# A change to a kernel

A Trainium2 kernel in raw Bass. Each change is traced through the code before it is run; then its result is given, and at the end why.

## The inputs

From the reference program:

~~~python
kernel_name = 'mk_recurrent_d1_jaxref_r8_4167d1'
~~~

The reference program's inputs, by name, type and shape:

~~~text
L0_attn_x: float32 [2, 1024, 128]
L0_attn_W_qkv: float32 [4, 128, 3072]
L0_attn_W_r: float32 [4, 128, 1024]
L0_attn_W_o: float32 [4, 1024, 128]
L0_attn_u: float32 [16, 64]
L0_attn_v: float32 [16, 64]
L0_attn_ln1_g: float32 [4, 128]
L0_attn_ln1_b: float32 [4, 128]
L0_attn_W_ff1: float32 [4, 128, 512]
L0_attn_b_ff1: float32 [4, 512]
L0_attn_W_ff2: float32 [4, 512, 128]
L0_attn_b_ff2: float32 [4, 128]
L0_attn_ln2_g: float32 [4, 128]
L0_attn_ln2_b: float32 [4, 128]
L0_ffn_w_router: float32 [8, 128]
L0_ffn_w_up: float32 [8, 512, 128]
L0_ffn_b_up: float32 [8, 512]
L0_ffn_w_down: float32 [8, 128, 512]
L0_ffn_b_down: float32 [8, 128]
~~~

## The kernel

This version passes the check below. Parts that the changes do not touch are left out, as marked.

~~~python
from contextlib import ExitStack
import concourse.bass as bass
from concourse import mybir
LAYERS, BATCH, SEQ, D, HEADS, DH, FF = 4, 2, 1024, 128, 16, 64, 512
EXPERTS, UP = 8, 512
PAIRS = HEADS // 2
# ... lines 7 to 16 stand in the diff
    f32r = mybir.dt.float32r
    ALU = mybir.AluOpType
    ACT = mybir.ActivationFunctionType
    AX = mybir.AxisListType.X
    SCALE = DH ** -0.5
    EPS = 1e-5
    ctx = ExitStack()
    with ctx:
        def sb(name, shape, dt=f32):
            return ctx.enter_context(nc.sbuf_tensor(name, shape, dt))
        def sem(name):
            return ctx.enter_context(nc.semaphore(name))
# ... lines 29 to 32 left out
        c_dram = nc.dram_tensor("c_scratch", [HEADS, 2, SEQ], f32).ap()
        rowsum_dram = nc.dram_tensor("rowsum_scratch", [PAIRS, 2, SEQ], f32).ap()
# ... lines 35 to 40 left out
        hT = sb("hT", [D, SEQ])
        h_hi = sb("h_hi", [D, SEQ], f32r)
        h_lo = sb("h_lo", [D, SEQ], f32r)
        big = sb("big", [128, 8 * SEQ])
# ... lines 45 to 50 left out
        q1 = sb("q1", [128, 2, 2, SEQ], f32r)
        q2 = sb("q2", [128, 2, 2, SEQ], f32r)
        k1 = sb("k1", [128, 2, 2, SEQ], f32r)
        k2 = sb("k2", [128, 2, 2, SEQ], f32r)
        qm = sb("qm", [128, 2, SEQ], f32r)
        kq_hi = sb("kq_hi", [128, 2, SEQ], f32r)
        kq_lo = sb("kq_lo", [128, 2, SEQ], f32r)
        v_slot = sb("v_slot", [128, 2, KT, 128])
# ... lines 59 to 65 stand in the diff
        rc_hi = sb("rc_hi", [128, 128], f32r)
        rc_lo = sb("rc_lo", [128, 128], f32r)
        rrow = sb("rrow", [2 * HEADS, SEQ], f32r)
# ... lines 69 to 71 left out
        rs_l = sb("rs_l", [128, 4])
# ... lines 73 to 80 stand in the diff
        lg = sb("lg", [128, 16, EXPERTS])
        w_rt = sb("w_rt", [D, EXPERTS])
        tie = sb("tie", [128, EXPERTS, EXPERTS])
        rt1 = sb("rt1", [128, 16, EXPERTS])
# ... lines 85 to 91 stand in the diff
        xT = flat_acc[:, 0:SEQ]
        yT = flat_probs[:, 0:SEQ].rearrange("p (t n) -> p t n", n=128)
        xn = big[:, 0:TOK]
        gacc = big[:, TOK:2 * TOK]
        gate_b = [big[:, TOK * (2 + i):TOK * (3 + i)] for i in range(2)]
# ... lines 97 to 104 left out
        bank = [ctx.enter_context(nc.psum_tensor(f"bank{i}", [128, HALF], f32)) for i in range(4)]
        mxp = ctx.enter_context(nc.psum_tensor("mxp", [128, 2, HALF], f32))
        pv = ctx.enter_context(nc.psum_tensor("pv", [128, HALF], f32))
        pj = ctx.enter_context(nc.psum_tensor("pj", [128, HALF], f32))
        acc_bank = [pv, pj]
        consts = sem("consts_loaded")
        ready0 = sem("constants_ready")
        seeded = sem("semaphores_seeded")
        x_in = sem("x_loaded")
        ln_t, ln_var, ln_rs, ln_y, ln_b, ln_out = (sem(s) for s in (
            "ln_transposed", "ln_variance", "ln_rstd", "ln_normalised", "ln_back", "ln_out"))
        dve_chain, act_chain = sem("dve_chain"), sem("act_chain")
        xn_out = sem("xn_stored")
        lg_done, route_ln, route_ex, route_g, route_tr, route_cp, route_out = (sem(s) for s in (
            "logits", "route_sub", "route_exp", "route_gates", "route_transposed", "route_copied", "route_stored"))
        e_in = [sem("expert_loaded0"), sem("expert_loaded1")]
# ... lines 121 to 135 stand in the diff
        add_done = [sem("sum_added0"), sem("sum_added1")]
        pv_ev, sum_mm, sum_cp, sum_out = sem("pv_evacuated"), sem("sum_mm"), sem("sum_copied"), sem("sums_stored")
        rc_in, rc_chain, rc_done, rrow_in = sem("sums_loaded"), sem("rc_chain"), sem("rc_done"), sem("rc_rows")
# ... lines 139 to 146 stand in the diff
        @block.sync
        def _(sp):
            for s, k in SEEDS:
                sp.sem_inc(s, k)
            sp.sem_inc(seeded, 1)
# ... lines 152 to 155 left out
            sp.dma_start(st_rT, a["rT"]).then_inc(consts, 16)
# ... lines 157 to 166 left out
            with sp.Fori(0, EXPERTS // 2) as ep:
                for s in range(2):
# ... lines 169 to 173 left out
                    sp.dma_start(gate_b[s], route_dram[bass.ds(e, 1), :].broadcast_to([128, TOK])).then_inc(e_in[s], 16)
# ... lines 175 to 179 left out
            def load_w(m, l, p):
                sp.wait_ge(w_split, m + 1)
                sp.wait_ge(seeded, 1)
                sp.dma_start(w_raw[:, 0:2, :], a["W_qkv"][l, :, 0:2 * SEQ].rearrange(
                    "d (t a n) -> d t a n", t=2, n=128)[:, :, p, :]).then_inc(wraw_in, 16)
# ... lines 185 to 208 stand in the diff
            def m_rows(m, s, half):
                sp.wait_ge(m_split, 2 * m + half + 1)
                for h in range(2):
# ... lines 212 to 266 stand in the diff
                    sp.dma_start(raw(rrow[0:HEADS, :]), raw(rc_hi[:, :])).then_inc(rrow_in, 16)
                    sp.dma_start(raw(rrow[HEADS:2 * HEADS, :]), raw(rc_lo[:, :])).then_inc(rrow_in, 16)
                sp.wait_ge(ln_out, 4 * b * LAYERS + 4 * LAYERS + 4)
                sp.dma_start(st_wv, a["xT"].rearrange("d (b n) -> d b n", b=BATCH)[:, b, :]).then_inc(fin_in, 16)
                sp.dma_start(st_wk, g_dram[b]).then_inc(fin_in, 16)
                sp.wait_ge(fin_done, 2 * b + 4)
                sp.dma_start(out_t.rearrange("d (b n) -> d b n", b=BATCH)[:, b, :], st_t0).then_inc(res_out, 16)
            sp.wait_ge(res_out, BATCH * 16 + 16)
        @block.tensor
        def _(pe):
            def ln(H, half):
                for i in range(4):
                    t = half * 4 + i
                    last = nc.tensor.transpose(mxp[:, half, i * 128:(i + 1) * 128], xT[:, t * 128:(t + 1) * 128], ident[:, :])
                last.then_inc(ln_t, 1)
            def ln_back(H, half):
                pe.wait_ge(ln_y, H + 1)
                for i in range(4):
                    last = nc.tensor.transpose(mxp[:, half, i * 128:(i + 1) * 128], yT[:, half * 4 + i, :], ident[:, :])
# ... lines 286 to 302 left out
            for t in range(16):
                last = nc.tensor.transpose(bank[t // 4][0:EXPERTS, (t % 4) * 128:(t % 4 + 1) * 128], lg[:, t, :], ident[:, :])
# ... lines 305 to 307 left out
            with pe.Fori(0, EXPERTS // 2) as ep:
                for s in range(2):
# ... lines 310 to 315 left out
                    def down(tc):
                        pe.wait_ge(mo_acc, e * 4 + tc + 7)
                        pe.wait_ge(gelu_done, (e * 4 + tc) * 4 + 8)
                        for f in range(4):
                            last = nc.tensor.matmul(acc_bank[tc % 2][:, :], e_dn[s][:, f, :], e_h[tc % 2][:, f, :],
                                                    start=(f == 0), stop=(f == 3))
                        last.then_inc(down_done, 1)
                    pe.wait_ge(e_in[s], ep * 64 + 64)
                    up(0)
                    for tc in range(4):
# ... lines 326 to 334 stand in the diff
                ops = [(w_hi, w, h_hi), (w_hi, w, h_lo), (w_lo, w, h_hi)]
                if kind == "k":
                    ops += [(w_hi, 2, r_hi), (w_hi, 2, r_lo), (w_lo, 2, r_hi)]
                for j, (wt, k, x) in enumerate(ops):
                    last = nc.tensor.matmul(pj[:, :], wt[:, k, :], x[:, cols], start=(j == 0), stop=(j == len(ops) - 1))
# ... lines 340 to 358 stand in the diff
                                 start=False, stop=True).then_inc(st_done, 1)
            def sums(n, half):
                for h in range(2):
# ... lines 362 to 387 stand in the diff
                        pe.wait_ge(pv_ev, 2 * n + half + 1)
                    if step == 0:
# ... lines 390 to 424 stand in the diff
                            pe.wait_ge(v_ev, 16 * g + i - 3)
                        b_i = (i + 2) % 4
                        if i in (2, 3):
# ... lines 428 to 434 stand in the diff
                        max_tile(n0, 0, t)
                        t += 1
# ... lines 437 to 450 stand in the diff
                        if i < 2 * PAIRS:
                            if i >= 4:
                                pe.wait_ge(vec_norm, 2 * PAIRS * g + i - 3)
                            nc.tensor.matmul(bank[i % 4][:, :], sel[:, i // 2, :], rrow[:, (i % 2) * HALF:(i % 2 + 1) * HALF],
                                             start=True, stop=True).then_inc(bc_mm, 1)
                        if i >= 3:
                            o = i - 3
                            pe.wait_ge(vec_norm, 2 * PAIRS * g + o + 1)
                            last = nc.tensor.matmul(acc_bank[o % 2][:, :], w_o[:, o // 2, :],
                                                    vecT[:, o // 2, (o % 2) * HALF:(o % 2 + 1) * HALF],
# ... lines 461 to 467 left out
                    for half in range(2):
                        ln_back(H + half, half)
                        pe.wait_ge(ln_out, H + half + 1)
                        hs = slice(half * HALF, (half + 1) * HALF)
# ... lines 472 to 488 left out
        def _(act):
# ... lines 490 to 510 left out
            with act.Fori(0, EXPERTS // 2) as ep:
                for s in range(2):
                    e = ep * 2 + s
                    act.wait_ge(e_in[s], ep * 64 + 64)
                    for tc in range(4):
                        act.wait_ge(down_done, e * 4 + tc + 1)
                        for f in range(4):
                            act.wait_ge(up_done, (e * 4 + tc) * 4 + f + 1)
                            nc.scalar.activation(e_h[tc % 2][:, f, :], bank[f][:, :], ACT.Gelu,
                                                 bias=bias_e[:, s, f:f + 1]).then_inc(gelu_done, 1)
            act.wait_ge(mo_acc, 4 * EXPERTS + 8)
# ... lines 522 to 550 stand in the diff
                    act.wait_ge(sum_out, 32 * n + 1)
                nc.scalar.activation(srow[:, half * HALF:(half + 1) * HALF], pj[:, :], ACT.Copy).then_inc(sum_cp, 1)
            with act.Fori(0, BATCH) as b:
                with act.Fori(0, LAYERS) as l:
                    g = b * LAYERS + l
# ... lines 556 to 570 stand in the diff
                        if i >= 4 and c == 0:
                            act.wait_ge(v_out[t % 2], 64 * g + 16 * (t // 2))
                        nc.scalar.activation((st_t0, st_t1)[t % 2][:, c * HALF:(c + 1) * HALF], bank[(i + 2) % 4][:, :],
                                             ACT.Copy).then_inc(v_ev, 1)
# ... lines 575 to 585 stand in the diff
                        ln(H + half, half, None)
                    for half in range(2):
                        hs = slice(half * HALF, (half + 1) * HALF)
                        ln_finish(H + half, half, hT[:, hs], par[:, 0:1], par[:, 1:2])
                        for f in range(4):
                            act.wait_ge(f1_mm, 8 * g + 4 * half + f + 1)
                            nc.scalar.activation(hid[:, f, hs], bank[f][:, :], ACT.Relu, bias=par[:, 5 + f:6 + f])\
                                .then_inc(f1_act, 1)
                    for half in range(2):
                        hs = slice(half * HALF, (half + 1) * HALF)
# ... lines 596 to 599 left out
                    for half in range(2):
                        hs = slice(half * HALF, (half + 1) * HALF)
                        ln_finish(H + 2 + half, half, hT[:, hs], par[:, 2:3], par[:, 3:4])
        @block.vector
        def _(dve):
# ... lines 605 to 667 left out
            with dve.Fori(0, EXPERTS // 2) as ep:
                for s in range(2):
                    e = ep * 2 + s
                    dve.wait_ge(e_in[s], ep * 64 + 64)
                    for tc in range(4):
# ... lines 673 to 675 left out
                        nc.vector.scalar_tensor_tensor(e_tmp, acc_bank[tc % 2][:, :], bias_e[:, s, 4:5], gate_b[s][:, ts],
                                                       op0=ALU.add, op1=ALU.mult).then_inc(wc_chain, 1)
                        dve.wait_ge(wc_chain, e * 4 + tc + RC + 1)
                        nc.vector.tensor_tensor(gacc[:, ts], gacc[:, ts], e_tmp, ALU.add).then_inc(mo_acc, 1)
            dve.wait_ge(sig, 1)
            nc.vector.tensor_tensor(gacc, gacc, gate_b[0], ALU.mult).then_inc(gfin, 1)
            WC0 = RC + 4 * EXPERTS
            def lo_half(m, i):
                kq, c = i // 2, i % 2
                cs = slice(c * HALF, (c + 1) * HALF)
                dve.wait_ge(hi_done, 4 * m + i + 1)
# ... lines 687 to 715 stand in the diff
                        nc.vector.tensor_copy(ac, pr).then_inc(add_done[0], 1)
# ... lines 717 to 752 stand in the diff
                    nc.vector.tensor_copy(rc_hi[:, :], rc[:, :]).then_inc(rc_chain, 1)
                    dve.wait_ge(rc_chain, 2 * g + 2)
                    nc.vector.tensor_tensor(rc_lo[:, :], rc[:, :], rc_hi[:, :].bitcast(f32), ALU.subtract).then_inc(rc_done, 1)
                    dve.wait_ge(pv_ev, 2 * (n0 + PAIRS) + 1)
                    for i in range(2 * PAIRS):
                        v = vecT[:, i // 2, (i % 2) * HALF:(i % 2 + 1) * HALF]
                        dve.wait_ge(bc_mm, 2 * PAIRS * g + i + 1)
# ... lines 760 to 766 stand in the diff
                            ln(4 * g + 4 + 2 * k + half, half, None)
                dve.wait_ge(ln_out, 4 * b * LAYERS + 4 * LAYERS + 4)
                dve.wait_ge(fin_in, b * 32 + 32)
                nc.vector.tensor_tensor(st_t0, hT[:, :], st_wk, ALU.mult).then_inc(fin_done, 1)
                dve.wait_ge(fin_done, 2 * b + 3)
                nc.vector.tensor_tensor(st_t0, st_t0, st_wv, ALU.add).then_inc(fin_done, 1)
        @block.gpsimd
        def _(pool):
            pool.wait_ge(seeded, 1)
            pool.wait_ge(ready0, 3)
            def split_w(m):
                pool.wait_ge(wraw_in, 32 * m + 32)
                pool.wait_ge(proj, 4 * m + 1)
                nc.gpsimd.tensor_tensor(w_hi[:, :, :], w_raw[:, :, :], zeros[:, 0:384].rearrange("p (a n) -> p a n", a=3),
                                        ALU.add).then_inc(split_chain, 1)
# ... lines 782 to 792 stand in the diff
                        nc.gpsimd.tensor_tensor(ac, pr, zeros[:, :], ALU.add).then_inc(add_done[1], 1)
                    else:
                        pool.wait_ge(add_done[1], 16 * n + step + 2)
                        nc.gpsimd.tensor_tensor(ac, ac, pr, ALU.add).then_inc(add_done[1], 1)
                    if split2 and step == SPLIT_AT:
                        split_w(n + 2)
            with pool.Fori(0, BATCH) as b:
                with pool.Fori(0, LAYERS) as l:
# ... lines 801 to 811 stand in the diff
    ang = pos[:, None] * freq[None, :].astype(np.float32)
    return np.ascontiguousarray(np.concatenate([np.sin(ang), np.cos(ang)], axis=-1).T.astype(np.float32))
def kernel(**inputs):
# ... lines 815 to 820 left out
    sel = np.zeros((2 * HEADS, PAIRS, 128), np.float32)
# ... lines 822 to 851 left out
~~~

## The check

Each version is built for the chip and then run in the instruction-level simulator with its race detector on. The run must end, and the outputs must be finite and agree with the reference within bounds. A version can fail by a data race, a semaphore race, a deadlock, NaN or inf, wrong values, a read of memory that it has not written, or a refusal by the build. The simulator fills memory that was never written with NaN and refuses most reads of bytes that still belong to an earlier tile.

## Change 1, to the kernel above

~~~diff
--- before.py
+++ after.py
@@ -7,10 +7,13 @@
 KT = SEQ // 128
 HALF = 512
 TOK = BATCH * SEQ
-MX_TILES = 16
+MX_TILES = 32
 PROJ = [("k", 0), ("k", 1), ("q", 0), ("q", 1)]
-MX_AT = [0, 0, 0, 0, 0, 0, 1, 2, 1, 2, 1, 2, 1, 2, 2, 2]
-SPLIT_AT = 6
+PROJ_AT = {6: 0, 7: 1, 11: 2, 13: 3}
+MX_AT = [0, 0, 0, 2, 3, 2, 3, 2, 3, 2, 3, 2, 3, 2, 3, 2]
+SPLIT_AT = 3
+EXP0 = 64
+TAIL_AT = 1
 SUM_AT = 9
 def build(nc, a, out_t):
     f32 = mybir.dt.float32
@@ -59,7 +62,8 @@
         w_raw = sb("w_raw", [D, 3, 128])
         w_hi = sb("w_hi", [D, 3, 128], f32r)
         w_lo = sb("w_lo", [D, 3, 128], f32r)
-        mx = sb("mx", [128, 2, 2, 4])
+        mx = sb("mx", [128, 2, 2, 4, 2])
+        mx_all = sb("mx_all", [128, 2, 2, 4])
         m_hl = sb("m_hl", [128, 2, 2, 2, 4], f32r)
         srow = sb("srow", [128, SEQ])
         rc = sb("rc", [128, 128])
@@ -73,8 +77,7 @@
         rs_y = sb("rs_y", [128, 4])
         rs_t = sb("rs_t", [128, 3, 4])
         rstd = sb("rstd", [128, 4])
-        c_hi = sb("c_hi", [HEADS, SEQ], f32r)
-        c_lo = sb("c_lo", [HEADS, SEQ], f32r)
+        c_hl = sb("c_hl", [HEADS, 2, SEQ], f32r)
         wku = sb("wku", [D, HEADS])
         wrv = sb("wrv", [D, HEADS])
         bias_e = sb("bias_e", [128, 2, 5])
@@ -85,7 +88,7 @@
         rt2 = sb("rt2", [128, 16, EXPERTS])
         rt3 = sb("rt3", [128, 16])
         vecT = big[:, :].rearrange("p (a n) -> p a n", a=PAIRS)
-        st_wv, st_wk, st_wr, st_rT, st_u, st_v, st_t0, st_t1 = (big[:, SEQ * i:SEQ * (i + 1)] for i in range(8))
+        st_wv, st_rT, st_t0, st_t1, st_wk, st_wr, st_u, st_v = (big[:, SEQ * i:SEQ * (i + 1)] for i in range(8))
         hid = big[:, 0:4 * SEQ].rearrange("p (f n) -> p f n", f=4)
         flat_acc = acc[:, :, :, :].rearrange("p a b n -> p (a b n)")
         flat_probs = probs[:, :, :].rearrange("p a n -> p (a n)")
@@ -121,15 +124,15 @@
         up_done, gelu_done, down_done, mo_acc = (sem(s) for s in ("up_done", "gelu_done", "down_done", "expert_added"))
         sig, gfin, g_out = sem("sigmoid_done"), sem("gate_final"), sem("gate_stored")
         h_in = sem("h_loaded")
-        layer_in, weights_in = sem("stage_a_loaded"), sem("layer_weights_loaded")
+        cw_in, layer_in, weights_in = sem("c_weights_loaded"), sem("stage_a_loaded"), sem("layer_weights_loaded")
         hh_done, hl_done = sem("h_hi_done"), sem("h_lo_done")
         wc_done, wc_chain = sem("c_weights_done"), sem("c_weights_chain")
         c_mm, c_hi_done, c_lo_done, c_out = sem("c_mm"), sem("c_hi_done"), sem("c_lo_done"), sem("c_stored")
         v_mm, v_ev, v_out = sem("v_mm"), sem("v_evacuated"), [sem("v_stored0"), sem("v_stored1")]
         wraw_in, w_split, proj = sem("w_raw_loaded"), sem("w_split"), sem("projected")
         hi_done, lo_done = sem("proj_hi_done"), sem("proj_lo_done")
-        dup_k, dup_q, v_in = sem("k_tiles_written"), sem("q_tiles_written"), sem("v_slot_loaded")
-        m_chain, split_chain = sem("m_hi_done"), sem("w_hi_done")
+        max_tiles, score_tiles, v_in = sem("max_tiles_written"), sem("score_tiles_written"), sem("v_slot_loaded")
+        m_chain, split_chain = sem("m_chain"), sem("w_hi_done")
         mx_mm, mx_red, m_split = sem("max_tile"), sem("max_reduced"), sem("max_split")
         m_row = [sem("m_rows0"), sem("m_rows1")]
         st_done, exp_done, pv_done = sem("scores"), sem("exps"), sem("pv_step")
@@ -139,8 +142,9 @@
         bc_mm, vec_norm, op_done, x1_done = sem("rc_broadcast"), sem("vec_normalised"), sem("out_projected"), sem("residual_done")
         f1_mm, f1_act, f2_mm, x2_done = sem("ff1_mm"), sem("ff1_act"), sem("ff2_mm"), sem("ff2_out")
         fin_in, fin_mul, fin_done, res_out = sem("final_loaded"), sem("final_mul"), sem("final_done"), sem("result_stored")
-        SEEDS = [(exp_done, 4), (pv_done, 2), (add_done[0], 2), (add_done[1], 2), (sum_cp, 1), (pv_ev, 1),
-                 (sum_mm, 3), (sum_out, 1), (dup_k, 1), (dup_q, 1), (mx_mm, 1), (mx_red, 1),
+        SEEDS = [(exp_done, EXP0 + 4), (pv_done, 2), (add_done[0], 2), (add_done[1], 2), (sum_cp, 1), (pv_ev, 1),
+                 (sum_mm, 3), (sum_out, 1), (max_tiles, 1), (score_tiles, 1), (mx_mm, 1), (mx_red, 2),
+                 (st_done, 1), (op_done, 1),
                  (proj, 1), (w_split, 1), (m_row[0], 1), (m_row[1], 1),
                  (mo_acc, 8), (gelu_done, 4), (down_done, 2), (fin_done, 2), (res_out, 16)]
         block = ctx.enter_context(nc.Block())
@@ -185,24 +189,23 @@
                 sp.dma_start(w_raw[:, 2, :], a["W_r"][l].rearrange("d (a n) -> d a n", n=128)[:, p, :]).then_inc(wraw_in, 16)
             def raw(x):
                 return x.bitcast(f32)
-            def k_tiles(m, p, s):
-                sp.wait_ge(lo_done, 4 * m + 2)
-                sp.wait_ge(sum_mm, 2 * m + 1)
+            def tiles(m, s, c_rows, v_free=None):
+                sp.wait_ge(lo_done, 4 * m + 4)
+                sp.wait_ge(mx_mm, 32 * m + 1)
                 for h in range(2):
-                    hi, lo = (raw(x[64 * h:64 * h + 64, 0, :]) for x in (kq_hi, kq_lo))
-                    sp.dma_start(raw(k1[0:64, s, h, :]), hi).then_inc(dup_k, 16)
-                    sp.dma_start(raw(k1[64:128, s, h, :]), lo).then_inc(dup_k, 16)
-                    sp.dma_start(raw(k2[0:64, s, h, :]), hi).then_inc(dup_k, 16)
-                    sp.dma_start(raw(k2[64:66, s, h, :]), c_dram[2 * p + h]).then_inc(dup_k, 16)
-            def q_tiles(m, s):
-                sp.wait_ge(lo_done, 4 * m + 4)
-                sp.wait_ge(mx_mm, 16 * m + 1)
+                    hs = slice(64 * h, 64 * h + 64)
+                    sp.dma_start(raw(k2[0:64, s, h, :]), raw(kq_hi[hs, 0, :])).then_inc(max_tiles, 16)
+                    sp.dma_start(raw(qm[0:64, h, :]), raw(kq_hi[hs, 1, :])).then_inc(max_tiles, 16)
+                    c_rows(h)
+                if v_free is not None:
+                    sp.wait_ge(pv_done, v_free)
                 for h in range(2):
-                    hi, lo = (raw(x[64 * h:64 * h + 64, 1, :]) for x in (kq_hi, kq_lo))
-                    sp.dma_start(raw(qm[0:64, h, :]), hi).then_inc(dup_q, 16)
-                    sp.dma_start(raw(q1[0:64, s, h, :]), hi).then_inc(dup_q, 16)
-                    sp.dma_start(raw(q1[64:128, s, h, :]), hi).then_inc(dup_q, 16)
-                    sp.dma_start(raw(q2[0:64, s, h, :]), lo).then_inc(dup_q, 16)
+                    hs = slice(64 * h, 64 * h + 64)
+                    sp.dma_start(raw(k1[0:64, s, h, :]), raw(kq_hi[hs, 0, :])).then_inc(score_tiles, 16)
+                    sp.dma_start(raw(k1[64:128, s, h, :]), raw(kq_lo[hs, 0, :])).then_inc(score_tiles, 16)
+                    sp.dma_start(raw(q1[0:64, s, h, :]), raw(kq_hi[hs, 1, :])).then_inc(score_tiles, 16)
+                    sp.dma_start(raw(q1[64:128, s, h, :]), raw(kq_hi[hs, 1, :])).then_inc(score_tiles, 16)
+                    sp.dma_start(raw(q2[0:64, s, h, :]), raw(kq_lo[hs, 1, :])).then_inc(score_tiles, 16)
             def load_v(g, m, p, s):
                 sp.dma_start(v_slot[:, s, :, :], v_dram.rearrange(
                     "t k (a n) -> k t a n", n=128)[:, :, p, :]).then_inc(v_in, 16)
@@ -212,55 +215,71 @@
                     for i in range(2):
                         sp.dma_start(raw(q2[66 + i:67 + i, s, h, half * HALF:(half + 1) * HALF]),
                                      raw(m_hl[:, half, h, i, :])).then_inc(m_row[half], 16)
-            def unit(g, l, p, s, prep, split2):
+            def store_sums(n, p):
+                sp.wait_ge(sum_cp, 2 * n + 3)
+                sp.wait_ge(seeded, 1)
+                for h in range(2):
+                    sp.dma_start(rowsum_dram.rearrange("a h n -> h a n")[h, p, :], srow[64 * h:64 * h + 1, :]).then_inc(sum_out, 16)
+            def unit(g, l, p, s, prev=True, proj2=True, nxt=True):
                 n = g * PAIRS + p
-                if split2:
+                if proj2:
                     load_w(n + 2, l, p + 2)
-                if prep:
-                    k_tiles(n + 1, p + 1, 1 - s)
-                    q_tiles(n + 1, 1 - s)
+                if nxt:
+                    sp.wait_ge(st_done, 32 * n + 1)
+                    tiles(n + 1, 1 - s, lambda h: sp.dma_start(
+                        raw(k2[64:66, 1 - s, h, :]), c_dram[2 * p + 2 + h]).then_inc(max_tiles, 16), 16 * n + 2)
                     load_v(g, n + 1, p + 1, 1 - s)
+                if prev:
+                    store_sums(n - 1, p - 1)
+                if nxt:
                     m_rows(n + 1, 1 - s, 0)
                     m_rows(n + 1, 1 - s, 1)
-                sp.wait_ge(sum_cp, 2 * n + 3)
-                for h in range(2):
-                    sp.dma_start(rowsum_dram.rearrange("a h n -> h a n")[h, p, :], srow[64 * h:64 * h + 1, :]).then_inc(sum_out, 16)
             with sp.Fori(0, BATCH) as b:
                 sp.wait_ge(res_out, 16 * b + 16)
                 sp.wait_ge(fin_done, 2 * b + 2)
                 sp.dma_start(hT[:, :], xn_dram[b]).then_inc(h_in, 16)
                 with sp.Fori(0, LAYERS) as l:
                     g = b * LAYERS + l
+                    load_w(g * PAIRS, l, 0)
+                    sp.wait_ge(op_done, 2 * g + 1)
+                    sp.dma_start(st_wk, a["W_qkv"][l, :, SEQ:2 * SEQ]).then_inc(cw_in, 16)
+                    sp.dma_start(st_u, a["u"].broadcast_to([128, SEQ])).then_inc(cw_in, 16)
+                    sp.dma_start(st_wr, a["W_r"][l]).then_inc(cw_in, 16)
+                    sp.dma_start(st_v, a["v"].broadcast_to([128, SEQ])).then_inc(cw_in, 16)
                     sp.wait_ge(ln_out, 4 * g + 4)
-                    load_w(g * PAIRS, l, 0)
-                    sp.dma_start(st_wk, a["W_qkv"][l, :, SEQ:2 * SEQ]).then_inc(layer_in, 16)
-                    sp.dma_start(st_wr, a["W_r"][l]).then_inc(layer_in, 16)
-                    sp.dma_start(st_u, a["u"].broadcast_to([128, SEQ])).then_inc(layer_in, 16)
-                    sp.dma_start(st_v, a["v"].broadcast_to([128, SEQ])).then_inc(layer_in, 16)
+                    sp.wait_ge(seeded, 1)
                     sp.dma_start(st_rT, a["rT"]).then_inc(layer_in, 16)
                     sp.dma_start(st_wv, a["W_qkv"][l, :, 2 * SEQ:3 * SEQ]).then_inc(layer_in, 16)
+                    load_w(g * PAIRS + 1, l, 1)
                     sp.dma_start(w_o[:, :, :], a["W_o"][l].rearrange("(a p) d -> p a d", p=128)).then_inc(weights_in, 16)
                     sp.dma_start(w_f1[:, :], a["W_ff1"][l]).then_inc(weights_in, 16)
                     sp.dma_start(w_f2[:, :, :], a["W_ff2"][l].rearrange("(c p) d -> p c d", p=128)).then_inc(weights_in, 16)
                     sp.dma_start(par[:, :], a["par"][l]).then_inc(weights_in, 16)
-                    load_w(g * PAIRS + 1, l, 1)
                     sp.wait_ge(c_lo_done, 2 * g + 2)
                     sp.wait_ge(c_hi_done, 2 * g + 2)
-                    sp.dma_start(c_dram[:, 0, :], raw(c_hi[:, :])).then_inc(c_out, 16)
-                    sp.dma_start(c_dram[:, 1, :], raw(c_lo[:, :])).then_inc(c_out, 16)
+                    def first_c(h):
+                        sp.dma_start(raw(k2[64:66, 0, h, :]), raw(c_hl[h:h + 1, :, :])).then_inc(max_tiles, 16)
+                    tiles(g * PAIRS, 0, first_c)
+                    sp.dma_start(c_dram[:, 0, :], raw(c_hl[:, 0, :])).then_inc(c_out, 16)
+                    sp.dma_start(c_dram[:, 1, :], raw(c_hl[:, 1, :])).then_inc(c_out, 16)
                     sp.wait_ge(c_out, 32 * g + 32)
-                    k_tiles(g * PAIRS, 0, 0)
-                    q_tiles(g * PAIRS, 0)
                     m_rows(g * PAIRS, 0, 0)
                     for i in range(2):
                         sp.wait_ge(v_out[i], 64 * g + 64)
                     load_v(g, g * PAIRS, 0, 0)
                     m_rows(g * PAIRS, 0, 1)
-                    with sp.Fori(0, PAIRS // 2 - 1) as j:
-                        unit(g, l, j * 2, 0, True, True)
-                        unit(g, l, j * 2 + 1, 1, True, True)
-                    unit(g, l, PAIRS - 2, 0, True, False)
-                    unit(g, l, PAIRS - 1, 1, False, False)
+                    with sp.Fori(0, 1) as p:
+                        unit(g, l, p, 0, prev=False)
+                    with sp.Fori(0, 2) as j:
+                        unit(g, l, j * 2 + 1, 1)
+                        unit(g, l, j * 2 + 2, 0)
+                    with sp.Fori(5, 6) as p:
+                        unit(g, l, p, 1)
+                    with sp.Fori(6, 7) as p:
+                        unit(g, l, p, 0, proj2=False)
+                    with sp.Fori(7, 8) as p:
+                        unit(g, l, p, 1, proj2=False, nxt=False)
+                    store_sums(g * PAIRS + 7, 7)
                     sp.wait_ge(sum_out, 32 * PAIRS * (g + 1) + 1)
                     sp.dma_start(rc[:, :], rowsum_dram.rearrange("a h (c n) -> (a h c) n", n=128)).then_inc(rc_in, 16)
                     sp.wait_ge(rc_done, g + 1)
@@ -326,9 +345,9 @@
                         if tc < 3:
                             up(tc + 1)
                         down(tc)
-            def project(m, i):
+            def project(m, i, after=(1, 2, 3)):
                 kind, c = PROJ[i]
-                if i:
+                if i in after:
                     pe.wait_ge(lo_done, 4 * m + i)
                 cols = slice(c * HALF, (c + 1) * HALF)
                 w = 1 if kind == "k" else 0
@@ -340,19 +359,18 @@
                 last.then_inc(proj, 1)
             def max_tile(m, s, t):
                 if t == 0:
-                    pe.wait_ge(dup_k, 128 * m + 129)
-                    pe.wait_ge(dup_q, 128 * m + 129)
-                half, h, j = t // 8, t // 4 % 2, t % 4
-                pe.wait_ge(mx_red, 16 * m + t + 1)
+                    pe.wait_ge(max_tiles, 96 * m + 97)
+                half, h, j, c = t // 16, t // 8 % 2, t // 2 % 4, t % 2
+                pe.wait_ge(mx_red, 32 * m + t + 1)
                 w = qm[0:66, h, half * HALF:(half + 1) * HALF].rearrange("p (q j) -> p j q", j=4)[:, j, :]
-                for c in range(2):
-                    last = nc.tensor.matmul(mxp[:, c, :], w, k2[0:66, s, h, c * HALF:(c + 1) * HALF], start=True, stop=True)
-                last.then_inc(mx_mm, 1)
+                nc.tensor.matmul(mxp[:, c, :], w, k2[0:66, s, h, c * HALF:(c + 1) * HALF],
+                                 start=True, stop=True).then_inc(mx_mm, 1)
             def scores(n, s, i):
                 half, kt, h = i // 16, i // 2 % 8, i % 2
                 if i % 16 == 0:
                     pe.wait_ge(m_row[half], 64 * n + 65)
-                pe.wait_ge(exp_done, 32 * n + i + 1)
+                    pe.wait_ge(score_tiles, 160 * n + 161)
+                pe.wait_ge(exp_done, EXP0 + 32 * n + i + 1)
                 ks, qs = slice(kt * 128, (kt + 1) * 128), slice(half * HALF, (half + 1) * HALF)
                 nc.tensor.matmul(bank[i % 4][:, :], k1[:, s, h, ks], q1[:, s, h, qs], start=True, stop=False)
                 nc.tensor.matmul(bank[i % 4][:, :], k2[0:68, s, h, ks], q2[0:68, s, h, qs],
@@ -362,26 +380,30 @@
                     pe.wait_ge(add_done[h], 16 * n + 8 * half + 10)
                     last = nc.tensor.matmul(pj[64 * h:64 * h + 64, :], ones[:, :], acc[:, half, h, :], start=True, stop=True)
                 last.then_inc(sum_mm, 1)
-            def unit(g, p, s, prep):
+            def unit(g, p, s, prev=True, proj2=True, nxt=True):
                 n = g * PAIRS + p
                 t = 0
                 for step in range(16):
                     half, kt = step // 8, step % 8
-                    if prep and step == 0:
-                        pe.wait_ge(w_split, n + 3)
-                        pe.wait_ge(sum_cp, 2 * n + 1)
-                    if prep and step < 4:
-                        project(n + 1, step)
-                    if prep and MX_AT[step] > 1:
+                    tiles = MX_AT[step] if nxt else 0
+                    if proj2 and step in PROJ_AT:
+                        i = PROJ_AT[step]
+                        if i == 0:
+                            pe.wait_ge(w_split, n + 4)
+                            pe.wait_ge(sum_cp, 2 * n + 1)
+                        if i == 2:
+                            pe.wait_ge(sum_cp, 2 * n + 2)
+                        project(n + 2, i, after=(1, 3))
+                    if tiles > 0:
                         max_tile(n + 1, 1 - s, t)
                         t += 1
                     if step < 15:
                         scores(n, s, 2 * step + 2)
                         scores(n, s, 2 * step + 3)
-                    elif prep:
+                    elif nxt:
                         scores(n + 1, 1 - s, 0)
                         scores(n + 1, 1 - s, 1)
-                    if prep and MX_AT[step] > 0:
+                    if tiles > 1:
                         max_tile(n + 1, 1 - s, t)
                         t += 1
                     if kt == 0:
@@ -390,35 +412,41 @@
                         pe.wait_ge(v_in, 16 * n + 16)
                     for h in range(2):
                         i = 2 * step + h
-                        pe.wait_ge(exp_done, 32 * n + i + 5)
+                        pe.wait_ge(exp_done, EXP0 + 32 * n + i + 5)
                         last = nc.tensor.matmul(pv[64 * h:64 * h + 64, :], v_slot[:, s, kt, 64 * h:64 * h + 64],
                                                 probs[:, i % 4, :], start=(kt == 0), stop=(kt == 7))
                     last.then_inc(pv_done, 1)
+                    if tiles > 2:
+                        max_tile(n + 1, 1 - s, t)
+                        t += 1
+                    if prev and step == TAIL_AT:
+                        if nxt:
+                            pe.wait_ge(lo_done, 4 * n + 8)
+                        pe.wait_ge(sum_cp, 2 * n)
+                        sums(n - 1, 1)
                     if step == SUM_AT:
-                        if prep:
-                            pe.wait_ge(lo_done, 4 * n + 8)
+                        if proj2:
+                            pe.wait_ge(lo_done, 4 * n + 10)
                         pe.wait_ge(sum_cp, 2 * n + 1)
                         sums(n, 0)
-                pe.wait_ge(sum_cp, 2 * n + 2)
-                sums(n, 1)
             with pe.Fori(0, BATCH) as b:
                 with pe.Fori(0, LAYERS) as l:
                     g = b * LAYERS + l
                     n0 = g * PAIRS
                     pe.wait_ge(ln_out, 4 * g + 4)
-                    pe.wait_ge(hh_done, g + 1)
-                    pe.wait_ge(hl_done, g + 1)
                     pe.wait_ge(w_split, n0 + 2)
                     for i in range(4):
+                        if i < 2:
+                            pe.wait_ge(hh_done, 2 * g + i + 1)
+                            pe.wait_ge(hl_done, 2 * g + i + 1)
                         project(n0, i)
-                        if i == 1:
-                            pe.wait_ge(wc_done, g + 1)
-                            for half in range(2):
-                                hs = slice(half * HALF, (half + 1) * HALF)
-                                nc.tensor.matmul(bank[half][0:HEADS, :], wku[:, :], hT[:, hs], start=True, stop=False)
-                                nc.tensor.matmul(bank[half][0:HEADS, :], wrv[:, :], st_rT[:, hs], start=False, stop=True)\
-                                    .then_inc(c_mm, 1)
-                    pe.wait_ge(layer_in, 96 * g + 96)
+                    pe.wait_ge(layer_in, 32 * g + 32)
+                    pe.wait_ge(wc_done, g + 1)
+                    for half in range(2):
+                        hs = slice(half * HALF, (half + 1) * HALF)
+                        nc.tensor.matmul(bank[half][0:HEADS, :], wku[:, :], hT[:, hs], start=True, stop=False)
+                        nc.tensor.matmul(bank[half][0:HEADS, :], wrv[:, :], st_rT[:, hs], start=False, stop=True)\
+                            .then_inc(c_mm, 1)
                     t = 0
                     for i in range(16):
                         if i >= 4:
@@ -428,7 +456,15 @@
                             pe.wait_ge(c_lo_done, 2 * g + i - 1)
                         nc.tensor.matmul(bank[b_i][:, :], hT[:, (i // 2) * 128:(i // 2 + 1) * 128],
                                          st_wv[:, (i % 2) * HALF:(i % 2 + 1) * HALF], start=True, stop=True).then_inc(v_mm, 1)
-                        if i >= 6:
+                        if i >= 7:
+                            for _ in range(2):
+                                max_tile(n0, 0, t)
+                                t += 1
+                    pe.wait_ge(w_split, n0 + 3)
+                    for i in range(4):
+                        pe.wait_ge(lo_done, 4 * (n0 + 1) + i)
+                        project(n0 + 1, i, after=())
+                        if t < MX_TILES:
                             max_tile(n0, 0, t)
                             t += 1
                     while t < MX_TILES:
@@ -437,14 +473,22 @@
                     pe.wait_ge(v_ev, 16 * g + 16)
                     scores(n0, 0, 0)
                     scores(n0, 0, 1)
-                    with pe.Fori(0, PAIRS // 2 - 1) as j:
-                        unit(g, j * 2, 0, True)
-                        unit(g, j * 2 + 1, 1, True)
-                    unit(g, PAIRS - 2, 0, True)
-                    unit(g, PAIRS - 1, 1, False)
+                    with pe.Fori(0, 1) as p:
+                        unit(g, p, 0, prev=False)
+                    with pe.Fori(0, 2) as j:
+                        unit(g, j * 2 + 1, 1)
+                        unit(g, j * 2 + 2, 0)
+                    with pe.Fori(5, 6) as p:
+                        unit(g, p, 1)
+                    with pe.Fori(6, 7) as p:
+                        unit(g, p, 0, proj2=False)
+                    with pe.Fori(7, 8) as p:
+                        unit(g, p, 1, proj2=False, nxt=False)
+                    pe.wait_ge(sum_cp, 2 * (n0 + 7) + 2)
+                    sums(n0 + 7, 1)
                     pe.wait_ge(rrow_in, 32 * g + 32)
                     pe.wait_ge(weights_in, 64 * g + 64)
-                    pe.wait_ge(exp_done, 32 * (n0 + PAIRS) + 4)
+                    pe.wait_ge(exp_done, EXP0 + 32 * (n0 + PAIRS) + 4)
                     pe.wait_ge(sum_cp, 2 * (n0 + PAIRS) + 1)
                     pe.wait_ge(pv_ev, 2 * (n0 + PAIRS) + 1)
                     for i in range(2 * PAIRS + 3):
@@ -522,29 +566,33 @@
             nc.scalar.activation(gate_b[0], gacc, ACT.Sigmoid).then_inc(sig, 1)
             def hi_half(m, i):
                 kq, c = i // 2, i % 2
-                if i % 2 == 0:
-                    act.wait_ge((dup_k, dup_q)[kq], 128 * m + 1)
+                if i == 0:
+                    act.wait_ge(max_tiles, 96 * m + 1)
+                    act.wait_ge(score_tiles, 160 * m + 1)
                 act.wait_ge(proj, 4 * m + i + 2)
                 nc.scalar.activation(kq_hi[:, kq, c * HALF:(c + 1) * HALF], pj[:, :], ACT.Copy).then_inc(hi_done, 1)
-            def unit(g, p, s, prep):
+            def unit(g, p, prev=True, proj2=True):
                 n = g * PAIRS + p
                 for step in range(16):
-                    half, kt = step // 8, step % 8
                     act.wait_ge(pv_done, 16 * n + step + 1)
                     for h in range(2):
                         act.wait_ge(add_done[h], 16 * n + step + 1)
                         i = 2 * step + h
-                        act.wait_ge(st_done, 32 * n + i + 1)
+                        act.wait_ge(st_done, 32 * n + i + 2)
                         nc.scalar.activation(probs[:, i % 4, :], bank[i % 4][:, :], ACT.Exp, scale=SCALE).then_inc(exp_done, 1)
-                    if prep and step < 4:
-                        hi_half(n + 1, step)
-                    if step == SUM_AT:
+                    if prev and step == 0:
+                        evacuate(n - 1, p - 1, 1)
+                    if step == 8:
+                        evacuate(n, p, 0)
+                    if proj2 and step in PROJ_AT:
+                        hi_half(n + 2, PROJ_AT[step])
+                    if prev and step == TAIL_AT + 1:
+                        sum_copy(n - 1, 1)
+                    if step == SUM_AT + 1:
                         sum_copy(n, 0)
-                    if kt == 7:
-                        act.wait_ge(pv_done, 16 * n + step + 3)
-                        nc.scalar.activation(big[:, bass.ds(p * SEQ + half * HALF, HALF)],
-                                             pv[:, :], ACT.Copy).then_inc(pv_ev, 1)
-                sum_copy(n, 1)
+            def evacuate(n, p, half):
+                act.wait_ge(pv_done, 16 * n + 8 * half + 10)
+                nc.scalar.activation(big[:, bass.ds(p * SEQ + half * HALF, HALF)], pv[:, :], ACT.Copy).then_inc(pv_ev, 1)
             def sum_copy(n, half):
                 act.wait_ge(sum_mm, 2 * n + half + 4)
                 if half == 0:
@@ -556,15 +604,15 @@
                     n0 = g * PAIRS
                     act.wait_ge(h_in, b * 16 + 16)
                     act.wait_ge(ln_out, 4 * g + 4)
-                    nc.scalar.activation(h_hi[:, :], hT[:, :], ACT.Copy).then_inc(hh_done, 1)
-                    for i in range(2):
+                    for half in range(2):
+                        hs = slice(half * HALF, (half + 1) * HALF)
+                        nc.scalar.activation(h_hi[:, hs], hT[:, hs], ACT.Copy).then_inc(hh_done, 1)
+                    for i in range(4):
                         hi_half(n0, i)
                     for half in range(2):
                         act.wait_ge(c_mm, 2 * g + half + 1)
-                        nc.scalar.activation(c_hi[:, half * HALF:(half + 1) * HALF], bank[half][0:HEADS, :], ACT.Copy)\
+                        nc.scalar.activation(c_hl[:, 0, half * HALF:(half + 1) * HALF], bank[half][0:HEADS, :], ACT.Copy)\
                             .then_inc(c_hi_done, 1)
-                    for i in range(2, 4):
-                        hi_half(n0, i)
                     for i in range(16):
                         t, c = i // 2, i % 2
                         act.wait_ge(v_mm, 16 * g + i + 1)
@@ -575,11 +623,20 @@
                         if c:
                             act.wait_ge(v_ev, 16 * g + i + 1)
                             act.dma_start(v_dram[t], (st_t0, st_t1)[t % 2]).then_inc(v_out[t % 2], 16)
-                    with act.Fori(0, PAIRS // 2 - 1) as j:
-                        unit(g, j * 2, 0, True)
-                        unit(g, j * 2 + 1, 1, True)
-                    unit(g, PAIRS - 2, 0, True)
-                    unit(g, PAIRS - 1, 1, False)
+                    for i in range(4):
+                        hi_half(n0 + 1, i)
+                    with act.Fori(0, 1) as p:
+                        unit(g, p, prev=False)
+                    with act.Fori(0, 4) as j:
+                        unit(g, j + 1)
+                    with act.Fori(5, 6) as p:
+                        unit(g, p)
+                    with act.Fori(6, 7) as p:
+                        unit(g, p, proj2=False)
+                    with act.Fori(7, 8) as p:
+                        unit(g, p, proj2=False)
+                    evacuate(n0 + 7, 7, 1)
+                    sum_copy(n0 + 7, 1)
                     H = 4 * g + 4
                     act.wait_ge(weights_in, 64 * g + 64)
                     for half in range(2):
@@ -687,29 +744,30 @@
                 nc.vector.tensor_tensor(kq_lo[:, kq, cs], pj[:, :], kq_hi[:, kq, cs].bitcast(f32), ALU.subtract)\
                     .then_inc(lo_done, 1)
             def max_reduce(m, t):
-                half, h, j = t // 8, t // 4 % 2, t % 4
-                dve.wait_ge(mx_mm, 16 * m + t + 2)
-                nc.vector.reduce_max(mx[:, half, h, j:j + 1], mxp[:, :, :].rearrange("p c n -> p (c n)"), AX).then_inc(mx_red, 1)
-                if t % 8 == 7:
-                    dve.wait_ge(mx_red, 16 * m + t + 2)
+                half, h, j, c = t // 16, t // 8 % 2, t // 2 % 4, t % 2
+                dve.wait_ge(mx_mm, 32 * m + t + 2)
+                nc.vector.reduce_max(mx[:, half, h, j, c:c + 1], mxp[:, c, :], AX).then_inc(mx_red, 1)
+                if t % 16 == 15:
+                    dve.wait_ge(mx_red, 32 * m + t + 3)
+                    nc.vector.tensor_tensor(mx_all[:, half, :, :], mx[:, half, :, :, 0], mx[:, half, :, :, 1],
+                                            ALU.max).then_inc(m_chain, 1)
+                    dve.wait_ge(m_chain, 4 * m + 2 * half + 1)
                     dve.wait_ge(m_row[half], 64 * m + 1)
-                    nc.vector.tensor_scalar(m_hl[:, half, :, 0, :], mx[:, half, :, :], -1.0, None, ALU.mult).then_inc(m_chain, 1)
-                    dve.wait_ge(m_chain, 2 * m + half + 1)
-                    nc.vector.scalar_tensor_tensor(m_hl[:, half, :, 1, :], mx[:, half, :, :], -1.0,
+                    nc.vector.tensor_scalar(m_hl[:, half, :, 0, :], mx_all[:, half, :, :], -1.0, None, ALU.mult).then_inc(m_chain, 1)
+                    dve.wait_ge(m_chain, 4 * m + 2 * half + 2)
+                    nc.vector.scalar_tensor_tensor(m_hl[:, half, :, 1, :], mx_all[:, half, :, :], -1.0,
                                                    m_hl[:, half, :, 0, :].bitcast(f32), op0=ALU.mult,
                                                    op1=ALU.subtract).then_inc(m_split, 1)
-            def unit(g, p, s, prep):
+            def unit(g, p, proj2=True, nxt=True):
                 n = g * PAIRS + p
                 t = 0
                 for step in range(16):
                     half, kt = step // 8, step % 8
-                    if prep and MX_AT[step] > 1:
+                    tiles = MX_AT[step] if nxt else 0
+                    for _ in range(min(tiles, 2)):
                         max_reduce(n + 1, t)
                         t += 1
-                    if prep and MX_AT[step] > 0:
-                        max_reduce(n + 1, t)
-                        t += 1
-                    dve.wait_ge(exp_done, 32 * n + 2 * step + 5)
+                    dve.wait_ge(exp_done, EXP0 + 32 * n + 2 * step + 5)
                     pr, ac = probs[:, 2 * step % 4, :], acc[:, half, 0, :]
                     if kt == 0:
                         dve.wait_ge(sum_mm, 2 * n + half + 2)
@@ -717,36 +775,47 @@
                     else:
                         dve.wait_ge(add_done[0], 16 * n + step + 2)
                         nc.vector.tensor_tensor(ac, ac, pr, ALU.add).then_inc(add_done[0], 1)
-                    if prep and step < 4:
-                        lo_half(n + 1, step)
+                    if proj2 and step in PROJ_AT:
+                        lo_half(n + 2, PROJ_AT[step])
+                    if tiles > 2:
+                        max_reduce(n + 1, t)
+                        t += 1
             with dve.Fori(0, BATCH) as b:
                 with dve.Fori(0, LAYERS) as l:
                     g = b * LAYERS + l
                     n0 = g * PAIRS
-                    dve.wait_ge(hh_done, g + 1)
-                    nc.vector.tensor_tensor(h_lo[:, :], hT[:, :], h_hi[:, :].bitcast(f32), ALU.subtract).then_inc(hl_done, 1)
-                    dve.wait_ge(layer_in, 96 * g + 96)
+                    for half in range(2):
+                        hs = slice(half * HALF, (half + 1) * HALF)
+                        dve.wait_ge(hh_done, 2 * g + half + 1)
+                        nc.vector.tensor_tensor(h_lo[:, hs], hT[:, hs], h_hi[:, hs].bitcast(f32), ALU.subtract).then_inc(hl_done, 1)
+                    lo_half(n0, 0)
+                    dve.wait_ge(cw_in, 64 * g + 64)
                     for i, (w, uv, o) in enumerate(((st_wk, st_u, wku), (st_wr, st_v, wrv))):
-                        nc.vector.tensor_tensor((st_t0, st_t1)[i], w, uv, ALU.mult).then_inc(wc_chain, 1)
+                        nc.vector.tensor_tensor(w, w, uv, ALU.mult).then_inc(wc_chain, 1)
+                        lo_half(n0, i + 1)
                         dve.wait_ge(wc_chain, WC0 + 2 * g + i + 1)
-                        last = nc.vector.tensor_reduce(o[:, :], (st_t0, st_t1)[i].rearrange("p (h d) -> p h d", d=DH), AX, ALU.add)
+                        last = nc.vector.tensor_reduce(o[:, :], w.rearrange("p (h d) -> p h d", d=DH), AX, ALU.add)
                     last.then_inc(wc_done, 1)
-                    for i in range(2):
-                        lo_half(n0, i)
+                    lo_half(n0, 3)
                     for half in range(2):
                         dve.wait_ge(c_hi_done, 2 * g + half + 1)
                         hs = slice(half * HALF, (half + 1) * HALF)
-                        nc.vector.tensor_tensor(c_lo[:, hs], bank[half][0:HEADS, :], c_hi[:, hs].bitcast(f32), ALU.subtract)\
+                        nc.vector.tensor_tensor(c_hl[:, 1, hs], bank[half][0:HEADS, :], c_hl[:, 0, hs].bitcast(f32), ALU.subtract)\
                             .then_inc(c_lo_done, 1)
-                    for i in range(2, 4):
-                        lo_half(n0, i)
-                    for t in range(MX_TILES):
+                    for t in range(18):
                         max_reduce(n0, t)
-                    with dve.Fori(0, PAIRS // 2 - 1) as j:
-                        unit(g, j * 2, 0, True)
-                        unit(g, j * 2 + 1, 1, True)
-                    unit(g, PAIRS - 2, 0, True)
-                    unit(g, PAIRS - 1, 1, False)
+                    for i in range(4):
+                        lo_half(n0 + 1, i)
+                        max_reduce(n0, 18 + i)
+                    for t in range(22, MX_TILES):
+                        max_reduce(n0, t)
+                    with dve.Fori(0, 3) as j:
+                        unit(g, j * 2)
+                        unit(g, j * 2 + 1)
+                    with dve.Fori(6, 7) as p:
+                        unit(g, p, proj2=False)
+                    with dve.Fori(7, 8) as p:
+                        unit(g, p, proj2=False, nxt=False)
                     dve.wait_ge(rc_in, 16 * g + 16)
                     nc.vector.reciprocal(rc[:, :], rc[:, :]).then_inc(rc_chain, 1)
                     dve.wait_ge(rc_chain, 2 * g + 1)
@@ -760,7 +829,7 @@
                         nc.vector.tensor_tensor(v, bank[i % 4][:, :], v, ALU.mult).then_inc(vec_norm, 1)
                     for half in range(2):
                         hs = slice(half * HALF, (half + 1) * HALF)
-                        dve.wait_ge(op_done, 2 * g + half + 1)
+                        dve.wait_ge(op_done, 2 * g + half + 2)
                         nc.vector.tensor_tensor(xT[:, hs], acc_bank[half][:, :], hT[:, hs], ALU.add).then_inc(x1_done, 1)
                     for k in range(2):
                         for half in range(2):
@@ -782,11 +851,11 @@
                 pool.wait_ge(split_chain, m + 1)
                 nc.gpsimd.tensor_tensor(w_lo[:, :, :], w_raw[:, :, :], w_hi[:, :, :].bitcast(f32), ALU.subtract)\
                     .then_inc(w_split, 1)
-            def unit(g, p, s, split2):
+            def unit(g, p, split2):
                 n = g * PAIRS + p
                 for step in range(16):
                     half, kt = step // 8, step % 8
-                    pool.wait_ge(exp_done, 32 * n + 2 * step + 6)
+                    pool.wait_ge(exp_done, EXP0 + 32 * n + 2 * step + 6)
                     pr, ac = probs[:, (2 * step + 1) % 4, :], acc[:, half, 1, :]
                     if kt == 0:
                         pool.wait_ge(sum_mm, 2 * n + half + 2)
@@ -801,11 +870,13 @@
                     g = b * LAYERS + l
                     split_w(g * PAIRS)
                     split_w(g * PAIRS + 1)
-                    with pool.Fori(0, PAIRS // 2 - 1) as j:
-                        unit(g, j * 2, 0, True)
-                        unit(g, j * 2 + 1, 1, True)
-                    unit(g, PAIRS - 2, 0, False)
-                    unit(g, PAIRS - 1, 1, False)
+                    with pool.Fori(0, 3) as j:
+                        unit(g, j * 2, True)
+                        unit(g, j * 2 + 1, True)
+                    with pool.Fori(6, 7) as p:
+                        unit(g, p, False)
+                    with pool.Fori(7, 8) as p:
+                        unit(g, p, False)
 def position_encoding(np):
     pos = np.arange(SEQ - 1, -1, -1, dtype=np.float32)
     freq = np.float32(1.0) / np.power(np.float32(10000.0), np.arange(0, D, 2, dtype=np.float32) / np.float32(D))
~~~

### Trace

1. Hunks in order.
- Constants: MX_TILES 32, PROJ_AT {6,7,11,13}, new MX_AT, SPLIT_AT 3, EXP0, TAIL_AT.
- SBUF: `mx` grows, `mx_all` is new, `c_hi`/`c_lo` become `c_hl`; the st_* slots of `big` are permuted.
- Semaphores: cw_in, max_tiles, score_tiles; seeds changed.
- SP: `tiles`, `store_sums`, `unit`, layer prologue.
- PE: projection two units ahead, one-bank max tiles, delayed sums.
- ACT: `evacuate`, delayed `sum_copy`, split h_hi.
- DVE: in-place weight product, max pairs. Pool: loop split.

2. Tile counts. MX_AT sums to 0+0+0+2+(3+2)*6 = 32: steps 3..15 are 2,3,2,3,...,2, seven 2s and six 3s, 14+18 = 32. PE places one tile before scores, one after, a third after PV. DVE takes min(tiles,2) before the add and the third after. Orders match. Prologue: i = 7..15 gives 18, four more beside the projections, then ten. DVE does 18, 4, 10. Equal.

3. max_tile semaphores. mx_red is seeded 2; tile T waits T+1, so T-1 reductions are needed: tile T-2 on the same bank c = T%2 is finished. mx_mm is seeded 1; the reduction of T waits T+2. At t%16==15, `mx_red >= 32m+t+3` means t+1 reductions of that unit are complete, including the present one. The pair maximum, then m_chain at +1 and +2 with four per m, are consistent. Can `mx_all[:, half]` be overwritten early? The next write is a unit later, behind that unit's own `mx_red` wait, which counts later reductions of the same queue, so it closes.

4. Tile DMAs. max_tiles receives per unit 2*(k2, qm, c) = 6*16 = 96; the wait 96m+97 with seed 1 matches. score_tiles has 2*5*16 = 160; the wait 160n+161 matches. ACT waits 96m+1 and 160m+1 before hi_half(m,0), so the copies of unit m-1 have landed before kq_hi is replaced; DVE follows hi_done for kq_lo.

5. Does `tiles(n+1)` overwrite live k2 or qm? The slot 1-s was last used by unit n-1. SP waits `st_done >= 32n+1`; with seed 1 that is 32n score matmuls complete, all of unit n-1. qm: `mx_mm >= 32m+1` is all max tiles of unit m-1 = n. For k1, q1, q2 the wait `pv_done >= 16n+2` with seed 2 means 16n steps; the scores already finished. v_slot parity is free at the same point. q2 rows 66,67 are written by m_rows after m_split of n+1, later than those waits. For the layer's first tiles, slot 0 was last used by unit 6 and the previous layer finished before ln_out. Good.

6. Can scores start with tiles? Unit n+1 scores wait m_row[half] and score_tiles. But SP order in unit: tiles, load_v, store_sums(n-1), m_rows. store_sums waits `sum_cp >= 2n+1`: seed 1, 2n copies, hence all sums of n-1. That comes at step 2 of ACT in unit n, before the max rows are needed. Its waits do not depend on SP work issued later than store_sums(n-1): ACT's half 0 copy waits `sum_out >= 32n+1`, meaning all stores of n-1. sum_copy(n,0) is at step 10, after store_sums(n-1) could run. No cycle.

7. Projection lookahead. PE at step 6 of unit n projects n+2; kq_hi must be free of n+1: ACT waits max_tiles 96(n+2)+1 and score_tiles 160(n+2)+1, all tile DMAs of n+1 landed; SP issues those in unit n after st_done 32n+1, the score tiles also after pv_done 16n+2, which is the beginning of unit n. SP must finish load_w(n+2) first: `w_split >= n+3` is split n+1 done; Pool does split n+1 at step 3 of unit n-1. Split n+2 runs at step 3 of unit n, and its `proj >= 4(n+2)+1` is projections through n+1, done in unit n-1. PE then waits w_split n+4, seed 1: n+3 splits, through index n+2. Matches.
For n = 0: projection n0+1 is in the prologue, with split n0+1 after proj 4(n0+1)+1, that is projection n0 complete. SP's load_w(g*PAIRS+1) waits w_split n0+2, split n0. Good. SP reaches it after op_done, ln_out and st_rT loads, none waiting on later projection.

8. pj sharing. Projections, sums and out-projection use pj. At step 1 `sums(n-1,1)`: waits lo_done 4n+8 when nxt, i.e. projections through unit n+1, and sum_cp 2n, seed 1 → 2n-1 copies, the half 0 copy of n-1. At step 6: sum_cp 2n+1, so 2n copies. Steps 7 and 13 use after=(1,3): lo_done 4(n+2)+1 and +3. At step 9: lo_done 4n+10 is 4(n+2)+2, halves 0 and 1. Step 11: sum_cp 2n+2. For unit 6 (proj2 False, nxt) 4n+8 is through unit 7. Unit 0 with prev False projects after the previous users. Prologue project(n0,i) for i = 0 follows ln_out of the prior layer, which consumed pj. In the prologue lo_done 4(n0+1)+i orders each. lo_done for the layer: 32 per layer, so 4m indexing holds.

9. ACT order versus PE. At step 1 PE finishes sums(n-1,1) after the PV; ACT copies it in step 2 after the exps. PE's step-1 pre-wait is lo_done 4n+8, from the unit n-1 step 13. PV of unit n, step 0 waits pv_ev (2n+half+1 → 2n evacuations); ACT evacuates (n-1,1) after exps of step 0, requiring `pv_done 16n+10-... ` = 16(n-1)+18 = 16n+2, all PV of n-1. The exps of step 0 wait pv_done 16n+1, one fewer. Scores for steps 0 and 1 are issued before that PV, and scores i wait exp i-4. Closed. For half 0, evacuate after step 8's exps needs 16n+10 = eight steps done; PV of step 8 waits it. Fine.

10. Score banks with exp/st: ACT `st_done >= 32n+i+2`, seed 1; EXP0 is added to every printed exp_done wait. Seeds are incremented on SP, and other waits may be satisfied only after them. SP's first waits on st_done, op_done come behind its own seeding.

11. `big` layout. New slots: wv 0, rT 1, t0 2, t1 3, wk 4, wr 5, u 6, v 7. hid is slots 0..3. cw_in loads go to slots 4..7 after `op_done >= 2g+1`: seed 1, 2g projections complete, so vecT has been read by all out-projections of the prior layer. op_done's increments, in left-out lines, number two per layer as the DVE wait shows. For b = 1, g = 4: final use of st_wk! At batch end SP loads st_wk from g_dram and DVE multiplies st_t0 = hT*st_wk; SP's next batch waits `res_out 16b+16` and `fin_done 2b+2` first, so cw_in loads come after. For g = 0: the gating phase uses big slots 0..7 (xn, gacc, gate_b); the out-loop load hT from xn_dram awaits, presumably, the unseen stores. cw_in writes slots 4..7 = gate_b and possibly more, where previously `ln_out >= 4g+4` preceded the st_* loads. At g = 0 op_done 1 is met by the seed. gate_b[0], slots 4-5, is read by the DVE final multiply. SP's earlier g_dram store must wait gfin, in left-out lines 175 to 179; a store of gacc needs gfin, which follows the multiply. gate_b[1] is read by the last expert adds, before sig and gfin. If SP issues that store before the layers, it closes; the deciding line is not printed.

12. evacuate writes `big` p*SEQ. First evacuation (slot 0 = st_wv) is ordered by ACT after unit 0's exps and pv_done, with PE's V matmuls earlier in order. Slot 2/3, t0/t1, are DMA'd to v_dram; unit 2 writes slot 2 long after SP's v_out waits feeding v_in. wk, wr, u, v were consumed before c_mm. st_rT load waits ln_out; hid and rT of the previous layer were finished. V staging t0: for i<4 no v_out wait, but after a batch's first layer its former users ended before ln_out, and at a batch's first layer ACT's `h_in` wait stands before it.

13. c path. PE waits layer_in 32g+32 (two loads) and wc_done; bank[0],bank[1] are read by ACT and DVE. V starts at bank 2,3; i = 2,3 use banks 0,1 after c_lo_done 2g+1, 2g+2. ACT now does hi_half 0..3 before c, DVE lo_half 0..3 too, with PE's project 0..3 first. wc_chain indexing: two per layer, wait WC0+2g+i+1; in-place product reads w, writes w, elementwise same addresses; reduction waits. cw_in 64g+64 is four loads.
c_hl[h:h+1,:,:] to k2[64:66]: 1x2x1024 to 2x1024, equal 2048 elements; source partition h, order hi then lo. first_c is ordered by c_lo_done/c_hi_done. The later overwrite of c_hl waits on max_tiles/c_out through later stages.

14. Is c_dram rewritten while read? Next layer's writes follow score users of the k2 rows. k2[64:66] of unit n+1 read of c_dram follows `c_out` on SP. Closed.

15. DVE order in prologue: max_reduce 18 then lo_half(n0+1,0). PE projection 0 waits lo_done 4(n0+1)+0, met by n0. PE tiles 18..: waits mx_red. m_row/m_split at t = 15 wait only m_row of earlier unit. ACT does 16 v_ev, then hi_half(n0+1), which waits max_tiles 96(n0+1)+1 and score_tiles: SP's tiles(n0) unconditional. V's PE wait v_ev i-3, ACT's v_out for i≥4 is its own DMA. No cycle. SP m_rows half 0 needs m_split after tile 15. load_v wait is fine.

16. Space: `mx` +64 bytes, mx_all 64, c_hl is 8 KiB like c_hi plus c_lo. Negligible growth.

17. Weighing: semaphore counts, banks and DMA reuse all close on printed lines. The riskiest new access is the early cw_in load into slots 4..7, closed by `sp.wait_ge(op_done, 2 * g + 1)` for later layers and resting on left-out store waits for the first. A residual risk is the race detector's view of seeded semaphores, where SP's added `sp.wait_ge(seeded, 1)` lines stand. The forecast is a pass.

Verdict before the run: it passes the check (chance of passing: 72 in 100).

### Result

The version failed with a semaphore race.

~~~text
SemaphoreRace: SP (I-357) increments semaphore 152:v_slot_loaded from 16 to 32 and is not ordered after PE (I-1517)'s wait for it >= 16, which can be met by SP (I-298) (incremented it to 16) and also by this update: on hardware the wait may pass after either.
~~~

## Trying a fix

The message concerns `v_slot_loaded`, printed as `v_in`. PE waits for 16 * n + 16, which is 16 in unit 0, while SP's `load_v` for unit 1 raises it from 16 to 32. The change set this off. The old `q_tiles` held SP for projections made inside unit n, past PE's wait. Now the projections of unit n+1 are finished earlier, and the added `sp.wait_ge(pv_done, v_free)` asks for 16 * n + 2. With the seed of 2 that counts only steps before unit n. Nothing orders the new load after PE's wait or after the landing of the load it counts. `max_tiles`, `score_tiles` and `m_row` are closed through `lo_done` and `m_split`. SP should wait for its previous V load, which keeps the early prefetch, whereas a later `pv_done` would delay it.

~~~diff
--- before.py
+++ after.py
@@ -229,4 +229,5 @@
                     tiles(n + 1, 1 - s, lambda h: sp.dma_start(
                         raw(k2[64:66, 1 - s, h, :]), c_dram[2 * p + 2 + h]).then_inc(max_tiles, 16), 16 * n + 2)
+                    sp.wait_ge(v_in, 16 * n + 16)
                     load_v(g, n + 1, p + 1, 1 - s)
                 if prev:
~~~

The increment for unit n+1 now follows every increment that PE's wait for unit n counts, so the later load cannot stand in for the earlier one. SP waits only for a load it has already issued, so no cycle arises, and no count changes. The prologue load stays ordered by the end of the previous layer. What remains is a second fault hidden by the first, most likely in the early `cw_in` loads at the first layer, which rest on left-out lines. Chance of passing: 76 in 100.

The patched version passed the check.

The run confirms that `sp.wait_ge(v_in, 16 * n + 16)` ends the race and that it hid no second fault in the check; the patched version was not run on a chip. The patch cures the fault: SP lets a V load go only once the one before it has landed. It gives up having two V loads in flight and keeps the lookahead. The doubt about `cw_in` was a guess at left-out lines.

## Why change 1 failed

An increment that a wait does not count is safe when it is ordered after the wait, or after the increments that the wait counted; the message shows one ordered after neither. Before the change, `project(n+1, 3)` ran at step 3 of unit n, behind PE's V wait at step 0. The Trainium skill's DMA page agrees: two DMAs in flight on one semaphore can fill a count before the first has landed. A chip could read stale `v_slot`.

The trace in hindsight. Step 5 checked only the buffer: "v_slot parity is free at the same point." Step 6 named `load_v` in SP's order and asked only about a cycle; no step took up PE's wait on `v_in`. That a free slot also makes its semaphore safe was assumed. Step 17 then declared "semaphore counts, banks and DMA reuse all close", which is false for `v_in`.

The printed code was enough: step 5 itself found that `16n+2` with seed 2 means 16n steps, so that wait asks for no PV step of unit n. Step 7 found that projections moved a unit earlier, yet did not ask what else the old `lo_done` wait had ordered. Step 17's residual risk, seeded semaphores, was not what the message names. The other recounted waits, in steps 3, 4 and 8, hold.

To carry over. When work is moved earlier, list which DMA completion waits its old position ordered. For each semaphore shared by successive loads, where a wait counts one load and not the next, check that the next load is issued only after the consumer has passed that wait, or after the loads that it counts have landed, apart from whether the buffer is free.
